# A change to a kernel

A Trainium2 kernel in raw Bass for eight cores. Each change is traced through the code before it is run; then its result is given, and at the end why.

## The inputs

From the reference program:

~~~python
kernel_name = 'mk_decoder_preln_d2_seqx_r8_15be74'
~~~

The reference program's inputs, by name, type and shape, before any split over the cores:

~~~text
x: float32 [4, 256, 256]
ctx_1024: float32 [4, 256, 128]
L0_attn_w_q: float32 [256, 256]
L0_attn_w_k: float32 [256, 256]
L0_attn_w_v: float32 [256, 256]
L0_attn_w_o: float32 [256, 256]
L0_xattn_in_proj_w: float32 [256, 128]
L0_xattn_conv_w: float32 [256, 1, 4]
L0_xattn_conv_b: float32 [256]
L0_xattn_x_proj_w: float32 [40, 256]
L0_xattn_dt_proj_w: float32 [256, 8]
L0_xattn_dt_proj_b: float32 [256]
L0_xattn_A_log: float32 [256, 16]
L0_xattn_D: float32 [256]
L0_ffn_c_fc: float32 [256, 1024]
L0_ffn_c_proj: float32 [256, 1024]
L1_attn_key: float32 [2, 256, 256]
L1_attn_value: float32 [2, 256, 256]
L1_attn_Wqkv: float32 [768, 256]
L1_attn_Wproj: float32 [256, 256]
L1_attn_bproj: float32 [256]
L1_xattn_Wq: float32 [256, 2048]
L1_xattn_Wk: float32 [128, 2048]
L1_xattn_Wv: float32 [128, 2048]
L1_xattn_Wo: float32 [2048, 256]
L1_xattn_gq: float32 [128]
L1_xattn_gk: float32 [128]
L1_ffn_wg: float32 [32, 256]
L1_ffn_w1: float32 [32, 256, 96]
L1_ffn_v1: float32 [32, 256, 96]
L1_ffn_w2: float32 [32, 96, 256]
~~~

## The kernel

This version passes the check below. Parts that the changes do not touch are left out, as marked.

~~~python
from contextlib import ExitStack
import concourse.bass as bass
from concourse import mybir
F32 = mybir.dt.float32
BF16 = mybir.dt.bfloat16
I32 = mybir.dt.int32
F32R = mybir.dt.float32r
ALU = mybir.AluOpType
ACT = mybir.ActivationFunctionType
AX = mybir.AxisListType
P = 128
B, S, D = 4, 256, 256
T = B * S // P
KD = D // P
TOK = B * S
CD = 128
H, HD = 16, 16
NS, DR, TAPS = 16, 8, 4
CSEG = S + TAPS - 1
F = 1024
KF = F // P
NCORES = 8
OH = H // B
OW = OH * HD
WAC = 3 * OW
XH, XD = 16, 128
XW = XH * XD
E, EF, TOPK = 32, 96, 8
GE = 4
NG = E // GE
GW = GE * EF
GT = GW // P
EPS = 1e-5
SBANKS = (0, 1)
DECAY_BANKS = (3, 6)
PAIRS = P // (2 * HD)
WO_BANKS = (4, 5, 0, 1)
GATED_BANKS = (0, 1, 4, 5)
CONTEXT_BANKS = ((6, 7), (2, 3))
# ... lines 40 to 45 stand in the diff
ROOT_FACTOR = ROOT_PART ** 5 * 3 / 8
NEG = -1e30
CPC = TAPS + 3 + NS
CREDIT = 4
class Own:
    def __init__(self, eng, sem):
        self.eng, self.sem, self.n = eng, sem, 0
    def __call__(self, ins):
        ins.then_inc(self.sem, 1)
        self.n += 1
        self.eng.wait_ge(self.sem, self.n)
def decoder(nc, a, out, b_scratch):
    with ExitStack() as ctx:
        def sb(name, shape, dt=F32):
# ... lines 60 to 62 left out
        bank = [ctx.enter_context(nc.psum_tensor(f"bank{i}", [P, 512], F32)) for i in range(8)]
# ... lines 64 to 76 left out
        mv = sb("mv", [P, T, 2])
        nv = sb("nv", [P, T])
        ny = sb("ny", [P, T])
        nt = sb("nt", [P, T])
# ... lines 81 to 83 left out
        QK = sb("QK", [P, 2, KD, TOK])
        QT, KT = QK[:, 0], QK[:, 1]
        ATTN = sb("ATTN", [P, 4224])
        V = ATTN[:, 0:2176].rearrange("p (t h d) -> p t h d", t=T, h=H)
# ... lines 88 to 91 left out
        rden = sb("rden", [P, 2, H])
# ... lines 93 to 102 left out
        CTXP = sb("CTXP", [P, B * CSEG])
        CTX = CTXP.rearrange("p (b l) -> p b l", b=B)
        CF = sb("CF", [P, KD, F])
        CPT = sb("CPT", [P, KF, D], BF16)
# ... lines 107 to 125 left out
        QS = CPT[:].rearrange("p k n -> p (k n)").bitcast(F32)[:, 0:B * P].rearrange("p (b q) -> p b q", b=B)
        ATO = sb("ATO", [P, B * OH, HD])
# ... lines 128 to 130 left out
        rdo = sb("rdo", [P, B * OH])
        VV = ATTN[:, 0:2 * XW].rearrange("p (t n) -> p t n", t=2)
        WKV = QK[:].rearrange("p a k n -> p (a k n)").rearrange("p (w n) -> p w n", w=2)
        KTC = QK[:].rearrange("p a k n -> p (a k n)").rearrange("p (h s) -> p h s", h=XH)
# ... lines 135 to 137 left out
        QO = X[:].rearrange("p t e -> p (t e)").rearrange("p (h b q) -> p h b q", h=OH, b=B)
# ... lines 139 to 156 left out
        CP = shared("CP", [P, KF, D])
# ... lines 158 to 163 left out
        inw = shared("inw", [P, KD, CD])
# ... lines 165 to 179 left out
        CFR = shared("CFR", [P, KD, F], F32R)
# ... lines 181 to 193 left out
        W2 = [w.rearrange("p (i e) -> p i e", e=D) for w in (W2A[:], CF[:].rearrange("p k n -> p (k n)"), KRAW[1])]
        together = (("inw", "pch_xpw"), ("own", "dtw"), ("wa", "wp", "bp", "gqk_wg"), ("we5", "we6"), ("w2_1", "w2_2"))
        group = {n: g for g in together for n in g}
        first = {n: group.get(n, (n,))[0] for n in a}
        whole = {n: 16 * len(group.get(n, (n,))) for n in a}
        load_sems = {n: sem(f"load_{n}") for n in a if first[n] == n}
        load = {n: load_sems[first[n]] for n in a}
# ... lines 201 to 204 left out
        def ev(name):
            if name not in names:
                names[name] = sem(name)
            return names[name]
# ... lines 209 to 213 left out
        def _(sp):
            def get(name, dst):
                sp.dma_start(dst, a[name]).then_inc(load[name], 16)
            get("inw", inw[:])
            get("pch_xpw", pch_xpw[:])
            get("x", X[:])
            get("ctxT", CTX[:, :, TAPS - 1:])
            get("w0", W0.rearrange("p k n -> p (k n)").rearrange("p (j k o) -> p j k o", j=4, k=KD))
            get("own", own_[:])
            get("dtw", dtw[3 * 2 * NS:, :])
            get("cf", CF[:])
            get("cp", CP[:])
            get("wa", WA[:])
            get("wp", WP[:])
            get("bp", bp[:])
            get("gqk_wg", gqk_wg[:])
            sp.wait_ge(ev("xd"), 2)
            sp.dma_start(b_scratch, XR[0:NS, :]).then_inc(ev("b_saved"), 16)
            sp.wait_ge(ev("b_saved"), 16)
            for n in range(NS):
                if n == 1:
                    sp.wait_ge(ev("dt_sum"), KD)
                if n >= len(BROWS):
# ... lines 237 to 244 stand in the diff
            get("wo", WO)
            sp.wait_ge(ev("pj_mm"), T)
            get("we4", WE[4])
            sp.wait_ge(ev("xn_t"), 8)
            get("we5", WE[5])
            get("we6", WE[6])
            sp.wait_ge(ev("kv_mm3"), 2)
            sp.wait_ge(ev("q_mm3"), 2)
            for g in range(4):
                get("we%d" % g, WE[g])
            get("w2_0", W2[0])
            sp.wait_ge(ev("s_mm3"), 8)
            get("we7", WE[7])
            sp.wait_ge(ev("kt_mm"), XH // 2)
            get("w2_1", W2[1])
            get("w2_2", W2[2])
            for name in load:
                sp.wait_ge(load[name], whole[name])
            sp.wait_ge(ev("x_final"), 1)
            sp.dma_start(out, XO[:]).then_inc(ev("stored"), 16)
            sp.wait_ge(ev("stored"), 16)
        @block.gpsimd
        def _(pool):
            own = Own(pool, own_p)
            pool.sem_inc(ev("y_acc"), CREDIT)
# ... lines 270 to 286 left out
            pool.wait_ge(load["inw"], whole["inw"])
            pool.wait_ge(load["pch_xpw"], whole["pch_xpw"])
# ... lines 289 to 294 left out
            def root(n, y, v):
                pool.wait_ge(ev("var"), n)
                pool.tensor_tensor(y, v, mhalf[:, 0:v.shape[-1]], ALU.pow).then_inc(ev("root"), 1)
            own(pool.memset(BC[:], 0.0))
            own(pool.tensor_tensor(comb[:], identf[:, 0:2 * NS], identf[:, 2 * NS:4 * NS], ALU.add))
            own(pool.tensor_tensor(comb[:], comb[:], identf[:, 4 * NS:6 * NS], ALU.add))
# ... lines 301 to 304 left out
            for j in range(4):
                pool.tensor_scalar(T2f[:, j * KD * D:(j + 1) * KD * D], W0f[:, j * KD * D:(j + 1) * KD * D],
                                   sw[:, j:j + 1], MAGIC, ALU.mult, ALU.add).then_inc(ev("w0_scaled"), 1)
# ... lines 308 to 313 left out
            for j in range(4):
                pool.tensor_scalar(W0T[:, j].rearrange("p k o -> p (k o)"), T2f[:, j * KD * D:(j + 1) * KD * D], -MAGIC,
                                   1.0, ALU.add, ALU.mult).then_inc(ev("w0t"), 1)
            pool.wait_ge(load["own"], whole["own"])
            for c in range(2):
                cs = slice(c * 512, c * 512 + 512)
# ... lines 320 to 328 left out
            def scan_inputs(m):
                n, half = m // 2, slice(m % 2 * 512, m % 2 * 512 + 512)
                pool.wait_ge(ev("b_row%d" % (n % len(BROWS))), 16 * (n // len(BROWS) + 1))
                if m >= 2:
                    pool.wait_ge(ev("scan"), CREDIT + 2 * (m - 2) + KD)
                pool.tensor_tensor(DBU[m % 2], DTU[:, :, half],
                                   BROWS[n % len(BROWS)][:, half].unsqueeze(1).broadcast_to([P, KD, 512]), ALU.mult
                                   ).then_inc(ev("dbu"), 1)
            def sum_states(m):
                pool.wait_ge(ev("cm"), CREDIT + m + 1)
                pool.wait_ge(ev("y_acc"), CREDIT + m)
                ys = Y[:, :, m % 2 * 512:m % 2 * 512 + 512]
                pool.tensor_tensor(ys, ys, PROD[:, m % 2].rearrange("p (k b) l -> p k (b l)", k=KD), ALU.add
                                   ).then_inc(ev("y_acc"), 1)
            pool.wait_ge(ev("dt_sum"), KD)
            half = slice(TOK // 2, TOK)
            pool.tensor_tensor(DTU[:, 0, half], DT[:, 0, half], U[:, 0, half], ALU.mult).then_inc(ev("dt_ready"), 1)
# ... lines 346 to 354 left out
            lo, hi = slice(0, T // 2), slice(T // 2, T)
            root(1, ny[:, lo], nv[:, lo])
            root(2, ny[:, hi], nv[:, hi])
            root(3, ny[:, lo], nv[:, lo])
            root(4, ny[:, hi], nv[:, hi])
            for i in range(T):
# ... lines 361 to 364 left out
                pool.tensor_scalar(QZ[:, i % 2, :], SQ[:, i % 2, :], -MAGIC, 1.0, ALU.add, ALU.mult
                                   ).then_inc(ev("qz"), 1)
                pool.wait_ge(ev("norm_root"), 1)
                t, q = i // 4, i % 4
                keys = KRAW[t][:, q * 512:q * 512 + 512].rearrange("p (h d) -> p h d", h=4)
                norms = rk[:, t * XH + 4 * q:t * XH + 4 * q + 4].unsqueeze(2).broadcast_to([P, 4, XD])
                pool.tensor_tensor(keys, keys, norms, ALU.mult).then_inc(ev("kn"), 1)
                if i == 5:
                    pool.wait_ge(ev("w_hi"), 1)
                    pool.tensor_tensor(WA2[1][:], WA[:], WA2[0][:].bitcast(F32), ALU.subtract).then_inc(ev("w_lo"), 1)
            root(5, ny[:, lo], nv[:, lo])
            root(6, ny[:, hi], nv[:, hi])
            root(7, ny[:, 0:1], nv[:, 0:1])
            root(8, ny[:, 0:1], nv[:, 0:1])
        @block.scalar
# ... lines 380 to 385 stand in the diff
            act.wait_ge(load["w0"], whole["w0"])
            for j in range(4):
                act.activation(U.rearrange("p k n -> p (k n)")[:, j * KD * D:(j + 1) * KD * D],
                               W0f[:, j * KD * D:(j + 1) * KD * D],
                               ACT.Abs, accum_out=absW[:, j:j + 1]).then_inc(ev("abs_w"), 1)
            act.wait_ge(ev("abs_w"), 4)
            act.wait_ge(load["cf"], whole["cf"])
            act.activation(U.rearrange("p k n -> p (k n)"), CF[:].rearrange("p k n -> p (k n)"), ACT.Abs,
                           accum_out=absW[:, 4:5]).then_inc(ev("abs_w"), 1)
            act.wait_ge(ev("abs_w"), 5)
            act.wait_ge(load["cp"], whole["cp"])
            act.activation(U.rearrange("p k n -> p (k n)"), CP[:].rearrange("p k n -> p (k n)"), ACT.Abs,
                           accum_out=absW[:, 5:6]).then_inc(ev("abs_w"), 1)
            act.wait_ge(ev("abs_w"), 6)
            for c in range(2):
                for k in range(KD):
                    act.wait_ge(ev("conv_mm"), 2 * c + k + 1)
                    act.activation(U[:, k, c * 512:c * 512 + 512], bank[4 + 2 * c + k][:], ACT.Silu,
# ... lines 404 to 410 left out
                for k in range(KD):
                    act.wait_ge(ev("dt_mm"), 2 * c + k + 1)
                    act.activation(T1[:, k, c * 512:c * 512 + 512], bank[5 + 2 * c - k][:], ACT.Abs,
                                   bias=pch[:, k, TAPS + 2:TAPS + 3]).then_inc(ev("dt_abs"), 1)
            act.wait_ge(ev("xq"), T)
            x_rows(0)
            act.wait_ge(ev("xq_t"), 1)
            act.activation(XQT[:, 0, :], bank[0][:].bitcast(BF16), ACT.Copy).then_inc(ev("xqt"), 1)
            x_rows(1)
            magnitudes(0)
            for c in range(2):
                act.wait_ge(ev("sbc_mm"), c + 1)
                act.activation(SBC[:, c * 512:c * 512 + 512], bank[2 + c][:], ACT.Copy).then_inc(ev("sbc"), 1)
# ... lines 424 to 429 stand in the diff
                act.wait_ge(ev("qk_mm0"), 4 + i + 1)
# ... lines 431 to 438 stand in the diff
                    t = 2 * i + j
                    ins = act.activation(V[:, t, :, 0:HD], bank[2 + i][:, j * D:(j + 1) * D].rearrange(
                        "p (h d) -> p h d", h=H), ACT.Copy, scale=co[:, t:t + 1])
                ins.then_inc(ev("v_out0"), 1)
            def exponentials(b, u):
                g, nk = H * b + u, 1 + u % 2
                act.wait_ge(ev("mx0"), g + 1)
                act.wait_ge(ev("t_mm0"), CREDIT + g - 1)
                sbank = bank[SBANKS[u % len(SBANKS)]]
                for j in range(2):
                    ins = act.activation(PR[:, u % 2, j, 0:nk * P], sbank[:, j * S:j * S + nk * P], ACT.Exp,
                                         bias=mx[:, u % 4, j:j + 1])
                ins.then_inc(ev("exp0"), 1)
            def probs_out(b, u):
                g, nk = H * b + u, 1 + u % 2
                act.wait_ge(ev("t_mm0"), CREDIT + g + 1)
                act.wait_ge(ev("o_mm0"), CREDIT + g - 1)
                act.activation(PT[:, u % 2, :, 0:nk, :], bank[2][:].rearrange(
                    "p (j k q) -> p j k q", j=2, k=2)[:, :, 0:nk, :], ACT.Copy).then_inc(ev("pt0"), 1)
            def decay(m):
                half = slice(m % 2 * 512, m % 2 * 512 + 512)
                for k in range(KD):
                    act.wait_ge(ev("scan"), CREDIT + 2 * m + k - 1)
                    act.activation(DECAY[k][:].rearrange("p (b l) -> p b l", b=2)[:, :, 1:],
                                   DT[:, k, half].rearrange("p (b l) -> p b l", b=2)[:, :, 1:],
                                   ACT.Exp, scale=A2[:, k, m // 2:m // 2 + 1]).then_inc(ev("da"), 1)
# ... lines 465 to 471 left out
            def key_rows(n):
                b, hp = n // (H // 2), n % (H // 2)
                if n % (H // 2 * 2) == 0:
                    act.wait_ge(ev("k_out"), 2 + b)
                if n >= PAIRS:
                    act.wait_ge(ev("s_mm0"), CREDIT + 2 * (n - PAIRS) + 2)
                act.activation(KM[:, hp % PAIRS, :], KT[:, hp // PAIRS, b * S:(b + 1) * S], ACT.Copy,
                               scale=own_[:, 8 + hp % PAIRS:9 + hp % PAIRS]).then_inc(ev("km"), 1)
            key_rows(0)
            key_rows(1)
            act.wait_ge(ev("a_neg"), 1)
            act.wait_ge(ev("dt_ready"), 2)
            decay(0)
            for g in range(H * B):
                exponentials(g // H, g % H)
                if g >= 1:
                    probs_out((g - 1) // H, (g - 1) % H)
                if g % 2 == 0 and g // 2 + 2 < H // 2 * B:
                    key_rows(g // 2 + 2)
                if g % 2 == 0 and g:
# ... lines 492 to 498 stand in the diff
                               ).then_inc(ev("ck_out"), 1)
                act.wait_ge(ev("ck_out"), u + 1)
                for j in range(4):
                    h = 4 * q + j
                    ins = act.activation(sqj[:, j % 2, j // 2 * XD:(j // 2 + 1) * XD], KRAW[t][:, h * XD:(h + 1) * XD],
# ... lines 504 to 521 stand in the diff
                act.wait_ge(ev("ln1"), half + 1)
# ... lines 523 to 532 stand in the diff
                    act.wait_ge(ev("xn_t"), 4 * (L - 2) + n + 1)
                    act.activation(XN2[0][:, n % 2, n // 2 * 512:n // 2 * 512 + 512], bank[XN_BANKS[L][n]][:], ACT.Copy
                                   ).then_inc(ev("xn_hi"), 1)
            act.wait_ge(ev("gated"), B)
            for u in range(4, 7):
                context(u)
            high(2, 0)
            context(7)
            for i in range(T + 2):
                if i == 3:
                    act.wait_ge(load["wa"], whole["wa"])
                    act.activation(WA2[0][:], WA[:], ACT.Copy).then_inc(ev("w_hi"), 1)
                if i < T:
                    act.wait_ge(ev("fc_mm"), i + 1)
                    if i >= 2:
                        act.wait_ge(ev("qz"), i - 1)
                    for c in range(2):
                        ins = act.activation(RL[:, i % 2, c * 512:c * 512 + 512], bank[2 * (i % 2) + c][:], ACT.Relu,
                                             scale=swi[:, 4:5])
                    ins.then_inc(ev("relu"), 1)
                    act.wait_ge(ev("relu"), i + 1)
                    act.activation(SQ[:, i % 2, :], RL[:, i % 2, :], ACT.Square).then_inc(ev("square"), 1)
                    if i == 0:
                        high(2, 1)
                if i >= 2:
                    t = i - 2
                    act.wait_ge(ev("qz_t"), t + 1)
                    if t >= 2:
# ... lines 561 to 566 stand in the diff
                act.activation(KTC[:, 2 * p:2 * p + 2, :].rearrange("p h s -> p (h s)"), bank[KT_BANKS[p]][:], ACT.Copy,
                               scale=g2[:]).then_inc(ev("kt_out"), 1)
            high(3, 0)
            for p in range(XH // 4):
                cross_keys_out(p)
            high(3, 1)
            for c in range(2):
                act.wait_ge(ev("kv_mm3"), c + 1)
                act.activation(KV3[:, c * 512:c * 512 + 512], bank[4 + c][:], ACT.Copy).then_inc(ev("kv_out3"), 1)
            def own_exp(u):
                act.wait_ge(ev("mx3"), u + 1)
                if u >= 2:
                    act.wait_ge(ev("t_mm3"), u - 1)
                for j in range(2):
                    ins = act.activation(PR[:, u % 2, j, :], bank[1 + u % 3][:, j * S:(j + 1) * S], ACT.Exp,
# ... lines 582 to 604 left out
            def cross_exp(p):
# ... lines 606 to 608 left out
                for j in range(2):
                    h = 2 * p + j
                    ins = act.activation(PR[:, p % 2, j, :], bank[(2, 3, 0)[p % 3]][:, j * S:(j + 1) * S], ACT.Exp,
# ... lines 612 to 617 left out
                act.activation(PT[:, p % 2], bank[4 + p % 2][:].rearrange("p (j k q) -> p j k q", j=2, k=2), ACT.Copy
                               ).then_inc(ev("cross_pt"), 1)
            def cross_heads_out(p):
                act.wait_ge(ev("cross_o_mm"), p + 1)
                if p >= 2:
                    act.wait_ge(ev("cross_y_mm"), p - 1)
                act.activation(OT[:, p % 2].rearrange("p j q -> p (j q)"), bank[6 + p % 2][:, 0:2 * P], ACT.Copy
                               ).then_inc(ev("cross_ot"), 1)
            for p in range(XH // 2 + 2):
                if p < XH // 2:
                    cross_exp(p)
                if 1 <= p <= XH // 2:
                    cross_probs_out(p - 1)
                if p >= 2:
# ... lines 632 to 637 stand in the diff
                    act.wait_ge(ev("moe_h"), g - 1)
                act.activation(SG[:, g % 2, :], bank[2 + 2 * (g % 2)][:, 0:GW], ACT.Silu).then_inc(ev("moe_sg"), 1)
            def hidden_out(g):
                act.wait_ge(ev("moe_t_mm"), g + 1)
                if g >= 2:
                    act.wait_ge(ev("moe_y_mm"), g - 1)
                act.activation(HT3[:, g % 2, :], bank[6 + g % 2][:, 0:GW], ACT.Copy).then_inc(ev("moe_ht"), 1)
            for g in range(NG + 1):
                if g < NG:
                    silu(g)
                if g >= 1:
                    hidden_out(g - 1)
        @block.vector
        def _(dve):
            own = Own(dve, own_v)
            def inverse_root(src, mul, add, out_scale, v, y, t, i):
                c = (ROOT_FACTOR * out_scale) ** -2
                own(dve.tensor_scalar(v, src, mul * c, add * c, ALU.mult, ALU.add))
                own(dve.tensor_scalar(i, v.bitcast(I32), 1, None, ALU.arith_shift_right))
                own(dve.tensor_scalar(y.bitcast(I32), i, -1.0, float(ROOT_BITS), ALU.mult, ALU.add))
                own(dve.tensor_tensor(t, y, y, ALU.mult))
                own(dve.scalar_tensor_tensor(t, t, -1.0, v, ALU.mult, ALU.mult))
                own(dve.scalar_tensor_tensor(y, t, ROOT_STEP1, y, ALU.add, ALU.mult))
                own(dve.tensor_tensor(t, y, y, ALU.mult))
                own(dve.scalar_tensor_tensor(t, t, -1.0, v, ALU.mult, ALU.mult))
                own(dve.scalar_tensor_tensor(t, t, ROOT_STEP2[0], t, ALU.add, ALU.mult))
                return dve.scalar_tensor_tensor(y, t, ROOT_STEP2[1], y, ALU.add, ALU.mult)
            def sums(tiles):
                for t in tiles:
                    ins = dve.bn_stats(stats[:, t, :], X[:, t, :])
                own(ins)
                for t in tiles:
                    ins = dve.bn_aggr(mv[:, t, :], stats[:, t, :])
                own(ins)
            def variance(n, v, src):
                dve.tensor_scalar(v, src, EPS, None, ALU.add).then_inc(ev("var"), 1)
                dve.wait_ge(ev("root"), n)
            def deviations(n, tiles):
                ts = slice(tiles[0], tiles[-1] + 1)
                variance(n, nv[:, ts], mv[:, ts, 1])
            def normalise(event, tiles):
                for t in tiles:
                    dve.tensor_scalar(XN[:, t, :], X[:, t, :], mv[:, t, 0:1], ny[:, t:t + 1], ALU.subtract, ALU.mult
                                      ).then_inc(ev(event), 1)
            halves = (range(T // 2), range(T // 2, T))
            def quantise(src):
                own(dve.tensor_reduce(am[:], src[:], AX.X, ALU.max, apply_absolute_value=True))
                own(dve.tensor_scalar(am[:], am[:], EPS, None, ALU.max))
# ... lines 686 to 688 left out
                for t in range(T):
                    ins = dve.tensor_scalar(src[:, t, :], src[:, t, :], sx[:, t:t + 1], MAGIC, ALU.mult, ALU.add)
# ... lines 691 to 697 left out
            for name in ("cm", "scan", "on0"):
                dve.sem_inc(ev(name), CREDIT)
            dve.wait_ge(load["x"], whole["x"])
            sums(range(T))
            own(inverse_root(mv[:, :, 1], 1.0, EPS, 1.0, nv[:], ny[:], nt[:], ni[:]))
            normalise("ln0", range(T))
            dve.wait_ge(ev("mean_mm"), 1)
            own(dve.tensor_scalar(swi[:, 0:4], bank[2][:, 0:4], 1.0 / (D * D), EPS, ALU.mult, ALU.max))
# ... lines 706 to 708 left out
            dve.wait_ge(load["own"], whole["own"])
# ... lines 710 to 714 left out
            def queries(i):
                dve.wait_ge(ev("qk_mm0"), i + 1)
                cs = slice(i // 2 * 512, i // 2 * 512 + 512)
                dve.scalar_tensor_tensor(QT[:, i % 2, cs], bank[i][:], cq[:, 0:1], SBC[:, cs], ALU.mult, ALU.mult
                                         ).then_inc(ev("q_raw"), 1)
            def b_and_c(c):
                cs = slice(c * 512, c * 512 + 512)
                dve.wait_ge(ev("xd"), c + 1)
                own(dve.tensor_copy(BCH[:, cs], XR[0:3 * 2 * NS, cs]))
                own(dve.scalar_tensor_tensor(BCF[:, cs], BCH[:, cs], cpart[:, 0:1], XR[0:3 * 2 * NS, cs],
                                             ALU.mult, ALU.add))
                own(dve.tensor_copy(BCH[:, cs], BCF[:, cs]))
                dve.scalar_tensor_tensor(BC[0:3 * 2 * NS, cs], BCH[:, cs], cpart[:, 1:2], BCF[:, cs], ALU.mult, ALU.add
                                         ).then_inc(ev("bc"), 1)
            def relu(c):
                for k in range(KD):
                    dve.wait_ge(ev("dt_abs"), 2 * c + k + 1)
                    dve.tensor_scalar(DT[:, k, c * 512:c * 512 + 512], bank[5 + 2 * c - k][:],
                                      pch[:, k, TAPS + 2:TAPS + 3], 0.0, ALU.add, ALU.max).then_inc(ev("dt_relu"), 1)
# ... lines 734 to 742 left out
            dve.tensor_scalar(T1, T2, 1.0, 1.0, ALU.add, ALU.subtract).then_inc(ev("dt_round"), 1)
# ... lines 744 to 750 left out
            for k in range(KD):
                ins = dve.tensor_tensor(DT[:, k], DT[:, k], T1[:, k], ALU.add)
            own(ins)
            for k in range(KD):
                dve.wait_ge(ev("dt_ln"), k + 1)
                dve.tensor_tensor(DT[:, k], DT[:, k], T3[:, k], ALU.add).then_inc(ev("dt_sum"), 1)
            dve.wait_ge(ev("dt_sum"), KD)
            half = slice(0, TOK // 2)
            dve.tensor_tensor(DTU[:, 0, half], DT[:, 0, half], U[:, 0, half], ALU.mult)
            dve.tensor_tensor(DTU[:, 1], DT[:, 1], U[:, 1], ALU.mult).then_inc(ev("dt_ready"), 1)
            def maxima(b, u):
                nk = 1 + u % 2
                sbank = bank[SBANKS[u % len(SBANKS)]]
                dve.wait_ge(ev("s_mm0"), CREDIT + H * b + u + 1)
                dve.tensor_reduce(mx[:, u % 4, :], sbank[:].rearrange("p (j k) -> p j k", j=2)[:, :, 0:nk * P],
                                  AX.X, ALU.max, negate=True).then_inc(ev("mx0"), 1)
            def scan(m):
                dve.wait_ge(ev("dbu"), m + 1)
                dve.wait_ge(ev("cm"), CREDIT + m)
                for k in range(KD):
                    dve.wait_ge(ev("da"), 2 * m + k + 1)
                    dve.tensor_tensor_scan(ST[:, k], DECAY[k][:], DBU[m % 2][:, k], 0.0, ALU.mult, ALU.add
                                           ).then_inc(ev("scan"), 1)
            def read_out(m):
                dve.wait_ge(ev("c_mm"), m + 1)
                dve.wait_ge(ev("scan"), CREDIT + 2 * m + KD)
                dve.wait_ge(ev("y_acc"), CREDIT + m - 1)
# ... lines 778 to 780 left out
            def attention_out(b, qt):
                dve.wait_ge(ev("o_mm0"), CREDIT + H * b + H - 1 + qt)
                if b == 0:
                    dve.wait_ge(ev("b_saved"), 16)
                o = bank[4 + qt][:, 0:H * (HD + 1)].rearrange("p (h d) -> p h d", h=H)
                own(dve.reciprocal(rden[:, qt], o[:, :, HD]))
                dve.tensor_tensor(ATT[:, 2 * b + qt, :].rearrange("p (h d) -> p h d", h=H), o[:, :, 0:HD],
                                  rden[:, qt].unsqueeze(2).broadcast_to([P, H, HD]), ALU.mult
                                  ).then_inc(ev("on0"), 1)
            def ahead(g):
                if g < H * B:
                    maxima(g // H, g % H)
            ahead(0)
            ahead(1)
            for m in range(2 * NS):
                ahead(2 * m + 2)
                scan(m)
                if m and 2 * m % H == 0:
                    attention_out(2 * m // H - 1, 0)
                ahead(2 * m + 3)
                read_out(m)
                if m and 2 * m % H == 0:
                    attention_out(2 * m // H - 1, 1)
            dve.wait_ge(ev("mean_mm"), 2)
            own(dve.tensor_scalar(swi[:, 4:6], bank[6][:, 4:6], 1.0 / (D * F), EPS, ALU.mult, ALU.max))
            dve.reciprocal(sw[:, 4:6], swi[:, 4:6]).then_inc(ev("scales"), 1)
            attention_out(B - 1, 0)
            attention_out(B - 1, 1)
            dve.wait_ge(ev("on0"), CREDIT + 2 * B)
# ... lines 810 to 815 stand in the diff
                    for j in range(2):
                        t = 2 * i + j
# ... lines 818 to 828 stand in the diff
            for b in range(B):
                dve.wait_ge(ev("sz"), 2 * b + 2)
                dve.tensor_tensor(gt[:, b], Y[:, :, b * S:(b + 1) * S], zs[:, b], ALU.mult
                                  ).then_inc(ev("gated"), 1)
            def add_gated(batches):
                for b in batches:
                    dve.wait_ge(ev("gated_t"), b + 1)
                    ins = dve.tensor_tensor(X[:, 2 * b:2 * b + 2, :], X[:, 2 * b:2 * b + 2, :],
                                            bank[GATED_BANKS[b]][:].rearrange("p (t e) -> p t e", t=2), ALU.add)
                own(ins)
            def low(L, half):
                for n in (2 * half, 2 * half + 1):
                    part = (slice(None), n % 2, slice(n // 2 * 512, n // 2 * 512 + 512))
                    dve.wait_ge(ev("xn_hi"), 4 * (L - 2) + n + 1)
                    dve.tensor_tensor(XN2[1][part], bank[XN_BANKS[L][n]][:], XN2[0][part].bitcast(F32), ALU.subtract
# ... lines 844 to 852 stand in the diff
            normalise("ln", halves[1])
            def root(src, out_scale, n, dst):
                inverse_root(src, 1.0 / XD, EPS, out_scale, src, dst, nwt[:, 0:n], nwi[:, 0:n]
                             ).then_inc(ev("norm_root"), 1)
            dve.wait_ge(load["gqk_wg"], whole["gqk_wg"])
            dve.tensor_tensor(g2[:], gqk[:, 0:1], gqk[:, 1:2], ALU.mult).then_inc(ev("g2"), 1)
            dve.wait_ge(ev("ssk"), 8)
            root(ssk[:], 1.0, 2 * XH, rk[:])
            for i in range(T + 3):
                if i < T:
                    dve.wait_ge(ev("relu"), i + 1)
                    own(dve.tensor_reduce(rm[:, i:i + 1], RL[:, i % 2, :], AX.X, ALU.max))
                    own(dve.tensor_scalar(rm[:, i:i + 1], rm[:, i:i + 1], rm[:, i:i + 1], EPS, ALU.mult, ALU.max))
# ... lines 866 to 868 left out
                    dve.tensor_scalar(SQ[:, i % 2, :], SQ[:, i % 2, :], rx[:, i:i + 1], MAGIC, ALU.mult, ALU.add
# ... lines 870 to 872 left out
                if i >= 3:
                    t = i - 3
                    if i == T:
                        dve.wait_ge(ev("ffn_out"), T // 2)
                        sums(halves[0])
                    elif i == T + 1:
                        deviations(5, halves[0])
                    elif i == T + 2:
                        normalise("ln", halves[0])
                    dve.wait_ge(ev("qz"), t + 1)
                    dve.wait_ge(ev("pj_mm"), t + 1)
                    dve.scalar_tensor_tensor(X[:, t, :], bank[6 + t % 2][:, 0:D], co2[:, t:t + 1], X[:, t, :],
                                             ALU.mult, ALU.add).then_inc(ev("ffn_out"), 1)
            dve.wait_ge(ev("ffn_out"), T)
            sums(halves[1])
            low(3, 0)
            deviations(6, halves[1])
            normalise("ln", halves[1])
            dve.wait_ge(load["own"], whole["own"])
            own(dve.tensor_scalar(XO[:], X[:, 0, :], own_[:, 0:1], None, ALU.mult))
            dve.scalar_tensor_tensor(XO[:], X[:, 1, :], own_[:, 1:2], XO[:], ALU.mult, ALU.add).then_inc(ev("own_x"), 1)
            dve.wait_ge(ev("own_x"), 1)
            low(3, 1)
            def own_queries(c):
                dve.wait_ge(ev("q_mm3"), c + 1)
                q = bank[6 + c][:].rearrange("p (b h n) -> p b h n", b=2, h=2)
                dst = QS[:, 2 * c:2 * c + 2, :]
                own(dve.tensor_scalar(dst, q[:, :, 0, :], own_[:, 0:1], None, ALU.mult))
                own(dve.scalar_tensor_tensor(dst, q[:, :, 1, :], own_[:, 1:2], dst, ALU.mult, ALU.add))
                for h in range(OH):
                    dve.tensor_scalar(QO[:, h, 2 * c:2 * c + 2], dst, own_[:, 2 + h:3 + h], None, ALU.mult
# ... lines 904 to 917 left out
            o = bank[4][:, 0:B * OH * (HD + 1)].rearrange("p (h d) -> p h d", h=B * OH)
            own(dve.reciprocal(rdo[:], o[:, :, HD]))
            dve.tensor_tensor(ATO[:], o[:, :, 0:HD], rdo[:].unsqueeze(2).broadcast_to([P, B * OH, HD]), ALU.mult
# ... lines 921 to 924 left out
            own(dve.tensor_tensor(XO[:], XO[:], bank[1][:, 0:D], ALU.add))
            def own_layernorm(xt_bank, n):
                own(dve.bn_stats(stats[:, 0, :], XO[:]))
                own(dve.bn_aggr(mv[:, 0, :], stats[:, 0, :]))
                variance(6 + n, nv[:, 0:1], mv[:, 0, 1:2])
                dve.tensor_scalar(XNO[:], XO[:], mv[:, 0, 0:1], ny[:, 0:1], ALU.subtract, ALU.mult
# ... lines 931 to 934 left out
            def query_norms(c):
                heads = slice(c * XH // 2, (c + 1) * XH // 2)
                dve.wait_ge(ev("sq_mm"), 2 * c + 2)
                own(dve.tensor_copy(ssq[:, heads], bank[c][:, heads]))
                root(ssq[:, heads], float(XD) ** -0.5, XH // 2, rs[:, heads])
# ... lines 940 to 962 left out
            own(dve.tensor_tensor(XO[:], XO[:], bank[1][:, 0:D], ALU.add))
# ... lines 964 to 966 left out
            dve.tensor_scalar(GL[:], bank[1][:, 0:E], gm[:, 0:1], None, ALU.add).then_inc(ev("gate_sub"), 1)
            dve.wait_ge(ev("gate_exp"), 1)
            own(dve.tensor_reduce(gm[:, 0:1], GS[:], AX.X, ALU.add))
# ... lines 970 to 974 left out
            own(dve.tensor_reduce(gm[:, 1:2], GS[:], AX.X, ALU.add))
# ... lines 976 to 986 left out
            dve.tensor_tensor(XO[:], XO[:], bank[0][:, 0:D], ALU.add).then_inc(ev("x_final"), 1)
        @block.tensor
        def _(pe):
# ... lines 990 to 995 left out
            for name in ("s_mm0", "t_mm0", "o_mm0"):
                pe.sem_inc(ev(name), CREDIT)
            pe.wait_ge(consts, 1)
            def keep_clock(n, b):
                for _ in range(n):
                    mm(bank[b][:], identb[:], identb[:].unsqueeze(1).broadcast_to([P, 4, P]))
            for k in range(KD):
                keep_clock((8, 1)[k], 3)
# ... lines 1004 to 1007 left out
            keep_clock(3, 3)
            pe.wait_ge(load["ctxT"], whole["ctxT"])
# ... lines 1010 to 1052 left out
            pe.wait_ge(load["dtw"], whole["dtw"])
# ... lines 1054 to 1078 left out
            def scores(b, u):
# ... lines 1080 to 1082 left out
                pe.wait_ge(ev("km"), H // 2 * b + hp + 1)
                if b % 2 == 0 and u == 0:
                    pe.wait_ge(ev("q_out0"), 2 + b)
                pe.wait_ge(ev("exp0"), CREDIT + H * b + u - len(SBANKS) + 1)
# ... lines 1087 to 1091 left out
                ins.then_inc(ev("s_mm0"), 1)
            def transposes(b, u):
                nk = 1 + u % 2
                pe.wait_ge(ev("exp0"), CREDIT + H * b + u + 1)
                pe.wait_ge(ev("pt0"), CREDIT + H * b + u)
# ... lines 1097 to 1101 left out
            def values(b, u):
                hp, qt = u // 2, u % 2
                nk = 1 + qt
                pe.wait_ge(ev("pt0"), CREDIT + H * b + u + 1)
                if hp == 0:
                    pe.wait_ge(ev("on0"), CREDIT + 2 * b - 1 + qt)
# ... lines 1108 to 1112 left out
                ins.then_inc(ev("o_mm0"), 1)
            def c_rows(m):
                pe.wait_ge(ev("cm"), CREDIT + m)
# ... lines 1116 to 1120 left out
            keep_clock(12, 0)
            scores(0, 0)
            scores(0, 1)
            pe.wait_ge(ev("v_out0"), 4)
            keep_clock(12, 2)
            for g in range(H * B):
                if g + 2 < H * B:
                    scores((g + 2) // H, (g + 2) % H)
                transposes(g // H, g % H)
                if g >= 1:
                    values((g - 1) // H, (g - 1) % H)
                if g % 2 == 0 and g:
                    c_rows(g // 2)
            pe.wait_ge(ev("abs_w"), 6)
            pe.wait_ge(ev("scan"), CREDIT + 2 * KD * NS)
# ... lines 1136 to 1154 stand in the diff
            pe.wait_ge(ev("xqt"), 4)
            for i in range(4):
                for j in range(2):
                    t = 2 * i + j
                    for k in range(KD):
# ... lines 1160 to 1166 stand in the diff
                pe.wait_ge(ev("gated"), b + 1)
                for l in range(2):
                    for k in range(KD):
                        ins = pe.transpose(bank[GATED_BANKS[b]][:, l * D + k * P:l * D + (k + 1) * P],
                                           gt[:, b, k, l * P:(l + 1) * P], identf[:])
                ins.then_inc(ev("gated_t"), 1)
            def transpose_xn(L, half):
                for k in range(KD):
                    n = 2 * half + k
                    for t in range(4):
                        if k == 0:
                            pe.wait_ge(ev("ln"), T * (L - 2) + 4 * half + t + 1)
                        ins = pe.transpose(bank[XN_BANKS[L][n]][:, t * P:(t + 1) * P],
                                           XN[:, 4 * half + t, k * P:(k + 1) * P], identf[:])
# ... lines 1181 to 1184 left out
            for u in range(4, 7):
                context(u)
            transpose_xn(2, 0)
            context(7)
            pe.wait_ge(ev("ck_out"), 7)
            keep_clock(8, 6)
            pe.wait_ge(ev("ffn_w"), 2)
            for i in range(T + 3):
                if i < T:
# ... lines 1194 to 1197 left out
                    for c in range(2):
                        for k in range(KD):
                            for j in range(2):
                                ins = mm(bank[2 * (i % 2) + c][:], XN2[j][:, k, i * P:(i + 1) * P],
                                         CFR[:, k, c * 512:c * 512 + 512], k + j == 0, k + j == KD)
# ... lines 1203 to 1215 left out
                if i >= 3:
# ... lines 1217 to 1222 left out
                    for k in range(KF):
                        ins = mm(bank[6 + t % 2][:, 0:D], HT[:, t % 2, k, :], CPT[:, k, :], k == 0, k == KF - 1)
# ... lines 1225 to 1242 left out
            for c in range(2):
                split_ready(3, 4 * c)
                for name, first, cols in (("kv_mm3", 4, slice(OW, 3 * OW)), ("q_mm3", 6, slice(0, 2 * OW))):
# ... lines 1246 to 1300 left out
            pe.wait_ge(load["wp"], whole["wp"])
# ... lines 1302 to 1315 left out
            pe.wait_ge(load["wq"], whole["wq"])
# ... lines 1317 to 1379 left out
            pe.wait_ge(load["wo"], whole["wo"])
# ... lines 1381 to 1389 left out
            keep_clock(14, 4)
            own_transpose(2, bank[0])
            pe.wait_ge(load["gqk_wg"], whole["gqk_wg"])
# ... lines 1393 to 1395 left out
            def gate_up(g):
                pe.wait_ge(load["we%d" % g], whole["we%d" % g])
# ... lines 1398 to 1410 left out
            def down(g):
                pe.wait_ge(ev("moe_ht"), g + 1)
                for j in range(GT):
                    i = GT * g + j
                    if i % 8 == 0:
                        pe.wait_ge(load["w2_%d" % (i // 8)], whole["w2_%d" % (i // 8)])
# ... lines 1417 to 1426 left out
                if g >= 1:
                    down(g - 1)
def kernel(**inputs):
    import numpy as np
    import concourse.bacc as bacc
    from concourse.bass_utils import run_bass_kernel_spmd
    v = {k: np.asarray(x) for k, x in inputs.items()}
    def rows(w, tiles):
        return w.reshape(tiles, P, -1).transpose(1, 0, 2)
    w0 = np.stack([rows(v["L0_attn_w_" + j].T, KD) for j in "qkvo"], axis=1)
    chan = np.concatenate([v["L0_xattn_conv_w"][:, 0, :], v["L0_xattn_conv_b"][:, None], v["L0_xattn_D"][:, None],
                           v["L0_xattn_dt_proj_b"][:, None], v["L0_xattn_A_log"]], axis=1)
    xp = v["L0_xattn_x_proj_w"].T
# ... lines 1440 to 1445 stand in the diff
        "pch_xpw": rows(np.concatenate([chan] + 3 * [xp[:, DR:]] + [xp[:, :DR]], axis=1), KD),
        "dtw": v["L0_xattn_dt_proj_w"].T,
        "cf": rows(v["L0_ffn_c_fc"], KD),
        "cp": rows(v["L0_ffn_c_proj"].T, KF),
        "bp": v["L1_attn_bproj"][None, :],
# ... lines 1451 to 1457 stand in the diff
    shared |= {"w2_%d" % i: w2[i] for i in range(3)}
    shared = {n: np.ascontiguousarray(x) for n, x in shared.items()}
    wqkv = v["L1_attn_Wqkv"].reshape(OH, B, 3, HD, D)
    wproj = v["L1_attn_Wproj"].T.reshape(B, OW, D)
    row = np.arange(P)
    pairs = (row[:, None] // (2 * HD) == np.arange(PAIRS)).astype(np.float32)
    cores = []
    for core in range(NCORES):
        batch, half = divmod(core, 2)
        order = [(batch + i) % B for i in range(B)]
        wq, wk, wv = (wqkv[:, batch, j].reshape(OW, D).T for j in range(3))
        own = np.zeros((P, 8), np.float32)
        own[:, half] = 1
# ... lines 1471 to 1474 left out
        cores.append({
            "x": rows(v["x"][order].reshape(TOK, D), T),
            "ctxT": v["ctx_1024"][order].transpose(2, 0, 1),
            "wa": rows(np.concatenate([wq, wk, wv], axis=1), KD),
            "wp": rows(wproj[order].reshape(D, D), KD),
            "own": np.concatenate([own, pairs], axis=1),
        })
    cores = [shared | {n: np.ascontiguousarray(x) for n, x in c.items()} for c in cores]
# ... lines 1483 to 1490 left out
    return np.concatenate([r.results[c]["out_dram"] for c in range(NCORES)]).reshape(B, S, D)
~~~

## The check

Each version is built for the chip and then run in the instruction-level simulator with its race detector on. The run must end, and the outputs must be finite and agree with the reference within bounds. A version can fail by a data race, a semaphore race, a deadlock, NaN or inf, wrong values, a read of memory that it has not written, or a refusal by the build. The simulator fills memory that was never written with NaN and refuses most reads of bytes that still belong to an earlier tile. The race detector takes semaphore waits and drains, with what follows from them, as order. Queue order serves between TensorE's matmuls and transposes, except in the row-tile case below; on another engine it does not order a compute instruction's write after an earlier compute instruction's read, whatever the distance. It also counts as data races, when nothing orders them, two engines on one PSUM bank and 32-partition quadrant, reads included; two matmuls from different row tiles of one tiling mode into one bank and quadrant; and two Pool instructions in which different Q7 cores both read or both write the same 16 partitions, the cores being counted from each operand's start partition. A wait on an engine's compute instruction covers its earlier compute instructions. Most reads of SBUF or PSUM bytes last written under another tensor's name are refused, padding included.

## Change 1, to the kernel above

~~~diff
--- before.py
+++ after.py
@@ -40,6 +40,7 @@
 KT_BANKS = (4, 5, 4, 5, 2, 3, 2, 3)
 XN_BANKS = {2: (0, 1, 6, 7), 3: (0, 1, 2, 3)}
 MAGIC = 1.5 * 2.0 ** 23
+UNITS = ((0, 0), (0, 2), (1, 0), (1, 2), (0, 1), (0, 3), (1, 1), (1, 3))
 ROOT_BITS = 0x5F1FFFF9
 ROOT_STEP1, ROOT_PART = 2.38924456, 0.703952253
 ROOT_STEP2 = (10 / (3 * ROOT_PART ** 2), 5 / ROOT_PART ** 4)
@@ -237,8 +238,10 @@
                     sp.wait_ge(ev("dbu"), 2 * (n - len(BROWS)) + 2)
                 sp.dma_start(BROWS[n % len(BROWS)], b_scratch[n:n + 1, :].broadcast_to([P, TOK])
                              ).then_inc(ev("b_row%d" % (n % len(BROWS))), 16)
-            sp.wait_ge(ev("s_mm0"), CREDIT + 16 * B)
-            get("wkv", WKV)
+            parts = QK[:].rearrange("p a k (b n) -> p (a k) b n", b=B)
+            for name, batches in (("wkv_a", slice(0, B - 1)), ("wkv_b", slice(B - 1, B))):
+                sp.wait_ge(ev("s_mm0"), CREDIT + H * batches.stop)
+                get(name, parts[:, :, batches, :])
             sp.wait_ge(ev("gated_t"), B)
             get("wq", WQ[:])
             sp.wait_ge(ev("qz"), T)
@@ -380,6 +383,7 @@
         def _(act):
             for name in ("exp0", "pt0"):
                 act.sem_inc(ev(name), CREDIT)
+            act.preload_act_table(ACT.Silu)
             for k in range(KD):
                 act.wait_ge(ev("tap_t"), k + 1)
                 act.activation(TAPT[:, k].rearrange("p j n -> p (j n)"), bank[k][:], ACT.Copy).then_inc(ev("tapt"), 1)
@@ -424,6 +428,7 @@
             magnitudes(1)
             act.wait_ge(ev("dt_abs"), 4)
             act.wait_ge(ev("w0t"), 4)
+            act.preload_act_table(ACT.Exp)
             act.activation(T2, T1, ACT.Exp, scale=-1.0).then_inc(ev("dt_exp"), 1)
             act.activation(A2[:], pch[:, :, TAPS + 3:], ACT.Exp).then_inc(ev("a_exp"), 1)
             for i in range(4):
@@ -431,8 +436,10 @@
                 act.activation(KT[:, i % 2, i // 2 * 512:i // 2 * 512 + 512], bank[i][:], ACT.Copy, scale=swi[:, 1:2]
                                ).then_inc(ev("k_raw"), 1)
             act.wait_ge(ev("dt_exp"), 1)
+            act.preload_act_table(ACT.Ln)
             for k in range(KD):
                 act.activation(T3[:, k, :], T2[:, k, :], ACT.Ln, bias=onesf[:, 0:1]).then_inc(ev("dt_ln"), 1)
+            act.preload_act_table(ACT.Exp)
             def values_out(i):
                 act.wait_ge(ev("v_mm0"), i + 1)
                 for j in range(2):
@@ -492,7 +499,7 @@
                     decay(g // 2)
             probs_out(B - 1, H - 1)
             def context(u):
-                t, q = u // 4, u % 4
+                t, q = UNITS[u]
                 act.wait_ge(ev("cv_mm"), u + 1)
                 act.activation(VV[:, t, q * 512:q * 512 + 512], bank[CONTEXT_BANKS[u % 2][1]][:], ACT.Copy)
                 act.activation(KRAW[t][:, q * 512:q * 512 + 512], bank[CONTEXT_BANKS[u % 2][0]][:], ACT.Copy
@@ -504,18 +511,22 @@
                                          ACT.Square, accum_out=ssk[:, t * XH + h:t * XH + h + 1])
                 ins.then_inc(ev("ssk"), 1)
                 act.wait_ge(ev("ssk"), u + 1)
+            act.preload_act_table(ACT.Silu)
+            act.wait_ge(ev("o_mm0"), CREDIT + 16 * B)
+            context(0)
             act.wait_ge(ev("scales"), 2)
             for raw, j in ((CP, 5), (CF, 4)):
                 act.activation(raw[:], raw[:], ACT.Copy, scale=sw[:, j:j + 1], bias=MAGIC).then_inc(ev("ffn_scaled"), 1)
-            act.wait_ge(ev("o_mm0"), CREDIT + 16 * B)
-            context(0)
             act.wait_ge(ev("xq_t"), 3)
             act.activation(XQT[:, 0, :], bank[0][:].bitcast(BF16), ACT.Copy).then_inc(ev("xqt"), 1)
-            for n, (raw, dst) in enumerate(((CP, CPT), (CF, CFR))):
+            context(1)
+            def ternary(n):
+                raw, dst = ((CP, CPT), (CF, CFR))[n]
                 act.wait_ge(ev("ffn_scaled"), n + 1)
                 if n == 1:
                     act.wait_ge(ev("ffn_w"), 1)
                 act.activation(dst[:], raw[:], ACT.Sign, bias=minus_magic[:]).then_inc(ev("ffn_w"), 1)
+            ternary(0)
             def gates(half):
                 if half == 0:
                     act.wait_ge(ev("y_acc"), CREDIT + 32)
@@ -523,10 +534,10 @@
                 for t in range(half * T // 2, (half + 1) * T // 2):
                     act.activation(T2.rearrange("p k n -> p (k n)")[:, t * D:(t + 1) * D], X[:, t, :], ACT.Silu,
                                    scale=ny[:, t:t + 1], bias=nt[:, t:t + 1]).then_inc(ev("sz"), 1)
-            context(1)
             gates(0)
+            ternary(1)
+            gates(1)
             context(2)
-            gates(1)
             context(3)
             def high(L, half):
                 for n in (2 * half, 2 * half + 1):
@@ -561,6 +572,7 @@
                         act.wait_ge(ev("pj_mm"), t - 1)
                     act.activation(HT[:, t % 2].rearrange("p k n -> p (k n)"), bank[4 + t % 2][:].bitcast(BF16),
                                    ACT.Copy).then_inc(ev("ht"), 1)
+            act.preload_act_table(ACT.Exp)
             act.wait_ge(ev("g2"), 1)
             def cross_keys_out(p):
                 act.wait_ge(ev("kt_mm"), p + 1)
@@ -632,6 +644,7 @@
                     cross_heads_out(p - 2)
             act.wait_ge(ev("gate_sub"), 1)
             act.activation(GS[:], GL[:], ACT.Exp).then_inc(ev("gate_exp"), 1)
+            act.preload_act_table(ACT.Silu)
             def silu(g):
                 act.wait_ge(ev("moe_gu_mm"), g + 1)
                 if g >= 2:
@@ -810,6 +823,11 @@
             quantise(ATT)
             own(dve.tensor_scalar(co[:], si[:], swi[:, 3:4], None, ALU.mult))
             xqt_high(4)
+            def shift_rows(half, tiles):
+                ts = slice(tiles[0], tiles[-1] + 1)
+                dve.wait_ge(ev("root"), half + 1)
+                dve.scalar_tensor_tensor(nt[:, ts], mv[:, ts, 0], -1.0, ny[:, ts], ALU.mult, ALU.mult
+                                         ).then_inc(ev("ln1"), 1)
             for tiles in halves:
                 for i in range(tiles[0] // 2, tiles[-1] // 2 + 1):
                     dve.wait_ge(ev("wo_mm"), i + 1)
@@ -818,11 +836,13 @@
                         ins = dve.scalar_tensor_tensor(X[:, t, :], bank[WO_BANKS[i]][:, j * D:(j + 1) * D],
                                                        co[:, t:t + 1], X[:, t, :], ALU.mult, ALU.add)
                 own(ins)
+                if tiles[0]:
+                    shift_rows(0, halves[0])
                 sums(tiles)
-                deviations(1 + tiles[0] // (T // 2), tiles)
                 ts = slice(tiles[0], tiles[-1] + 1)
-                dve.scalar_tensor_tensor(nt[:, ts], mv[:, ts, 0], -1.0, ny[:, ts], ALU.mult, ALU.mult
-                                         ).then_inc(ev("ln1"), 1)
+                dve.tensor_scalar(nv[:, ts], mv[:, ts, 1], EPS, None, ALU.add).then_inc(ev("var"), 1)
+                if tiles[0]:
+                    shift_rows(1, halves[1])
             zs = T2.rearrange("p k n -> p (k n)").rearrange("p (b k l) -> p b k l", b=B, k=KD)
             gt = T1.rearrange("p k n -> p (k n)").rearrange("p (b k l) -> p b k l", b=B, k=KD)
             dve.wait_ge(ev("y_acc"), CREDIT + 32)
@@ -844,9 +864,10 @@
                                       ).then_inc(ev("xn_lo"), 1)
             add_gated(range(B // 2))
             sums(halves[0])
-            deviations(3, halves[0])
+            dve.tensor_scalar(nv[:, 0:T // 2], mv[:, 0:T // 2, 1], EPS, None, ALU.add).then_inc(ev("var"), 1)
+            add_gated(range(B // 2, B))
+            dve.wait_ge(ev("root"), 3)
             normalise("ln", halves[0])
-            add_gated(range(B // 2, B))
             sums(halves[1])
             deviations(4, halves[1])
             low(2, 0)
@@ -1136,19 +1157,22 @@
             mm(bank[6][:, 4:6], onesf[:], absW[:, 4:6]).then_inc(ev("mean_mm"), 1)
             values(B - 1, H - 1)
             def context(u):
-                t, q = u // 4, u % 4
+                t, q = UNITS[u]
                 if u == 0:
+                    pe.wait_ge(load["wkv_a"], whole["wkv_a"])
                     pe.wait_ge(ev("scales"), 2)
                     pe.wait_ge(ev("cm"), CREDIT + 32)
                 elif u > 1:
                     pe.wait_ge(ev("ck_out"), u - 1)
+                if u == 4:
+                    pe.wait_ge(load["wkv_b"], whole["wkv_b"])
                 rows = CTX[:, 0, TAPS - 1 + t * P:TAPS - 1 + (t + 1) * P]
                 for w in range(2):
                     ins = mm(bank[CONTEXT_BANKS[u % 2][w]][:], rows, WKV[:, w, q * 512:q * 512 + 512])
                 ins.then_inc(ev("cv_mm"), 1)
-            pe.wait_ge(load["wkv"], whole["wkv"])
             context(0)
             pe.wait_ge(ev("pt0"), CREDIT + H * B)
+            context(1)
             keep_clock(5, 2)
             transpose_xq(T)
             keep_clock(4, 2)
@@ -1160,7 +1184,7 @@
                         ins = mm(bank[WO_BANKS[i]][:, j * D:(j + 1) * D], XQT[:, k, t * P:(t + 1) * P], W0T[:, 3, k, :],
                                  k == 0, k == KD - 1)
                 ins.then_inc(ev("wo_mm"), 1)
-            for u in range(1, 4):
+            for u in range(2, 4):
                 context(u)
             gt = T1.rearrange("p k n -> p (k n)").rearrange("p (b k l) -> p b k l", b=B, k=KD)
             for b in range(B):
@@ -1440,6 +1464,7 @@
     w13 = np.stack([v["L1_ffn_" + j].transpose(1, 0, 2).reshape(KD, P, NG, GW) for j in ("w1", "v1")])
     we = w13.transpose(3, 2, 0, 1, 4)
     w2 = v["L1_ffn_w2"].reshape(3, NG * GT // 3, P, D).transpose(0, 2, 1, 3)
+    wkv = np.stack([v["L1_xattn_Wk"], v["L1_xattn_Wv"]], axis=1).reshape(CD, 2 * KD, B, -1)
     shared = {
         "w0": w0,
         "inw": rows(v["L0_xattn_in_proj_w"], KD),
@@ -1451,7 +1476,8 @@
         "gqk_wg": np.concatenate([v["L1_xattn_gq"][:, None], v["L1_xattn_gk"][:, None],
                                   rows(v["L1_ffn_wg"].T, KD).reshape(P, KD * E)], axis=1),
         "wq": rows(v["L1_xattn_Wq"], KD),
-        "wkv": np.stack([v["L1_xattn_Wk"], v["L1_xattn_Wv"]], axis=1),
+        "wkv_a": wkv[:, :, 0:B - 1],
+        "wkv_b": wkv[:, :, B - 1:],
         "wo": v["L1_xattn_Wo"].reshape(XH, XD, D).transpose(1, 0, 2),
     }
     shared |= {"we%d" % g: we[g] for g in range(NG)}
~~~

### Trace

1. The diff in order.
   - `UNITS`: new order of the (t, q) pairs.
   - SP: `wkv` becomes `wkv_a` and `wkv_b`, DMAs into QK.
   - ACT: seven `preload_act_table` calls.
   - ACT: `context(u)` takes `UNITS`; `context(0)` moves before the scaling, `context(1)` after the XQT copy; `ternary` is split around `gates`, and `gates(1)` goes before `context(2)`.
   - DVE: `shift_rows`, `var`/`root`/`ln1` order, nv, ny, nt, mv.
   - DVE: `add_gated(2..3)` moves before the third root's wait.
   - PE: `context` waits on the two loads, and `context(1)` moves before `keep_clock(5, 2)`, banks 2 and 3.
   - Host: `wkv` is reshaped and split.

2. Shapes of the split. QK is [128, 2, 2, 1024]; `parts` is [128, 4, 4, 256]. `wkv_a` gets [128, 4, 3, 256], `wkv_b` [128, 4, 1, 256]. The host array [128, 2, 2048] reshaped to (128, 4, 4, 256) gives the same two shapes. In WKV, column n of w is k*1024 + b*256 + r. q=0 is k=0, b 0 and 1; q=2 is k=1, b 0 and 1; q=1 and q=3 are b 2 and 3. The first four `UNITS` use q 0 and 2, so only `wkv_a`; the last four need both, and `if u == 4` waits for `wkv_b`. The values land where they are read.

3. Does `wkv_a` overwrite Q or K in use? SP waits `s_mm0` at CREDIT + H*3 = 4 + 48. Scores of batches 0 to 2 are then complete, and each waited for `km`, so the KT reads of `key_rows` for those batches are done too. Batch 3 lives in columns 768:1024 of each row group, which `wkv_a` does not name. `wkv_b` waits for 4 + 64. `q_out0` at 4 and `k_out` at 4 are met before batch 2's scores, so QT and KT writes are also complete. Each load has its own semaphore and whole = 16. This closes.

4. DVE reordering. Low half: nv lo is written, `var` 1; Pool `root(1)` writes ny lo. In the high pass `shift_rows(0, ...)` waits `root` 1 and gives `ln1` 1; `sums` and `var` 2 follow, then `shift_rows(1, ...)` waits `root` 2 and gives `ln1` 2. ACT's `gates(half)` wait `ln1` at half + 1, which agrees. Is mv lo rewritten under a read? `own` in `sums(halves[1])` is waited on after `shift_rows(0)`, and `own` in `add_gated` follows `shift_rows(1)`; each covers the earlier reads.

5. Third root. `var` 3 is raised after `sums(halves[0])`; Pool then rewrites ny lo. Its old readers are `shift_rows(0)`, already covered, and ACT's `gates(0)`, covered since DVE waited `sz` at 8 before gating. `add_gated(2..3)` touches only X tiles 4 to 7, whose gate reads are in the same `sz` count. `dve.wait_ge(ev("root"), 3)` precedes `normalise`. `deviations(4, ...)` rewrites nv hi after `root` 2 was waited on. Nothing is open.

6. ACT order. `ternary(0)` waits `ffn_scaled` 1 and `ternary(1)` waits 2 and `ffn_w` 1; the same engine raised these earlier. PE context 2 waits `ck_out` 1 and context 3 waits `ck_out` 2, both raised by ACT copies that need no later PE work, so no cycle shows. `context(2)` now writes KRAW[1] and VV tile 1 before `gated` has reached B. The aliases of KRAW lie in lines left out, so this point is not decided. The preloads add no memory operand.

7. PE, banks of the moved unit. `CONTEXT_BANKS[1]` is (2, 3). The printed sequence is `context(0)`, `pe.wait_ge(ev("pt0"), CREDIT + H * B)`, `context(1)`, `keep_clock(5, 2)`, `transpose_xq(T)`, `keep_clock(4, 2)`. Before `context(1)`, bank 2's last PT copy is done (`pt0` 68) and bank 3, a decay bank, is free by the `scan` wait. Thus the write into the banks is in order.

8. What happens to bank 2 afterwards? `context(1)` puts the keys product, w=0, in bank 2 and the values in bank 3, and raises `cv_mm` to 2. `keep_clock(5, 2)` is next on the queue: `mm(bank[b][:], identb[:], ...)` with b=2 writes all 512 columns of bank 2, five times. No wait stands between. The ACT reader is `act.activation(KRAW[t][...], bank[CONTEXT_BANKS[u % 2][0]][:], ACT.Copy)` with u=1, bank 2. In the old order both clock keepers came before `context(1)`, so their output was free to be lost.

9. Does a wait put the ACT read before the keepers? ACT reaches `context(1)` only after `act.wait_ge(ev("xq_t"), 3)`. From the names, `xq_t` 3 would come from `transpose_xq(T)`, after `keep_clock(5, 2)`; its body is left out. If so, the first keeper has surely replaced the keys, and the wait orders it before the read. For `keep_clock(4, 2)` to be ordered after the read, PE could wait on `ck_out` 2 or on a later ACT compute instruction, but the next such wait is context 3's, well after. The following visible wait is `xqt` 4, also after the keeper, and ACT raises its `xqt` before the bank 2 read. So four full writes of bank 2 and ACT's read are unordered.

10. Is this a conflict by the chip's rules? The Trainium skill's PSUM page says that a TensorE write and a ScalarE read on one bank and quadrant need a semaphore between them, whatever the address. Here all four quadrants and the same bytes are shared. TensorE's queue order serves only between the matmuls, not against ACT.

11. Weighing. The split load, root order and gate order hold where printed; the KRAW alias is unseen. The certain fault is bank 2: keep-clock matmuls follow `context(1)` with nothing ordering them against ACT's copy to KRAW. It also spoils the keys for (0, 2), but the race detector should report the unordered PSUM access before any comparison of outputs. The forecast is a data race on bank 2.

Verdict before the run: it fails with a data race (chance of passing: 3 in 100).

### Result

The version failed with a data race.

~~~text
PsumBankConflict: PSUM bank conflict (core 0): Activation READ(bank2) and the earlier PE WRITE(bank2) both use PSUM bank 2, partitions 0-31, and nothing orders them: the earlier instruction is PE instruction #821 and engine Activation is only synchronized with PE instructions through #809.
Prior Instruction I-4057 :  PE Matmult out=[dt.float32@bank2_set:[[512, 128], [1, 512]]] in=[dt.bfloat16@identb_set:[[128, 128], [0, 4], [1, 128]], dt.bfloat16@identb_set:[[128, 128], [1, 128]]] start_tensor_calc=True stop_tensor_calc=True tile_size=(128, 128) tile_position=(0, 0) 
Current Instruction I-1252 : ACT Activation out=[dt.float32@QTC_set+1024:[[2048, 128], [1, 512]]] in=[dt.float32@bank2_set:[[512, 128], [1, 512]], 0, 1, 0] func=ActivationFunctionType.Copy  update:S[ck_out]++1
~~~

## Trying a fix

Steps 8 to 10 found this fault: PE #821 is a full-width clock keeper on bank2, Activation is synchronized only through #809, and its copy raising ck_out reads that bank. The repair puts both keepers before context(1)'s products; moving context(1) down does that without another wait.

~~~diff
--- before.py
+++ after.py
@@ -1173,8 +1173,8 @@
             context(0)
             pe.wait_ge(ev("pt0"), CREDIT + H * B)
-            context(1)
             keep_clock(5, 2)
             transpose_xq(T)
             keep_clock(4, 2)
+            context(1)
             pe.wait_ge(ev("xqt"), 4)
             for i in range(4):
~~~

Both keepers now precede context(1) on TensorE's queue, so cv_mm 2 covers them and the keys stay in bank 2. Unit 1 still runs before the wo matmuls, as the change wanted. ACT waits xq_t 3 before cv_mm 2, and neither needs its own context(1) first, so no cycle appears. The remaining risk is the early context(2) write to KRAW[1], whose aliases are in left-out lines. Chance of passing: 83 in 100.

The patched version failed with a data race.

~~~text
RaceCondition: Single-core race (core 0)
WRITE(Y) without proper synchronization with prior op READ(Y) which is DVE instruction #317, but this WRITE is only synchronized with DVE instructions through #316.
Prior Instruction I-2332 : DVE TensorTensor wait:S[sz]>=2 out=[dt.float32@da_mem_set:[[2048, 128], [1, 512]]] in=[dt.float32@Y_set:[[2048, 128], [1024, 2], [1, 256]], dt.float32@PROD_set:[[2048, 128], [1, 512]]] op=AluOpType.mult  update:S[gated]++1
Current Instruction I-1277 : ACT Activation out=[dt.float32@Y_set:[[2048, 128], [1, 512]]] in=[dt.float32@bank6_set:[[512, 128], [1, 512]], 0, 1, 0] func=ActivationFunctionType.Copy  update:S[ck_out]++1
~~~

### A second try, on top of the first

The bank 2 conflict is gone; the first patch held, and a second fault that it hid now shows. ACT's copy from bank6 into Y is unordered against DVE #317, the b=0 gating multiply, while ACT is synchronized only through #316. Bank 6 receives the keys of even units. Since `UNITS` makes unit 2 the pair (1, 0), `context(2)` writes KRAW[1], which the message shows to be Y, before `act.wait_ge(ev("gated"), B)`. The old units 1 to 3 all had t=0. Units 2 and 3 write columns 0:512 and 1024:1536, that is batches 0 and 1 of both k rows. DVE reads those for b=0 and b=1, so the repair needs `gated` at 2 before `context(2)`. The same wait covers `context(3)`. Waiting for B would be more than these columns need, and the later units already have it.

~~~diff
--- before.py
+++ after.py
@@ -538,4 +538,5 @@
             ternary(1)
             gates(1)
+            act.wait_ge(ev("gated"), 2)
             context(2)
             context(3)
~~~

With gated at 2, both DVE reads of the overwritten columns are complete; batches 2 and 3 use other columns. The wait adds no cycle: the second gating needs sz 4, which ACT raises in gates(0), before the wait. The wo matmuls it follows need no ck_out above 1. VV tile 1 lies in ATTN, whose other aliases are partly left out, and a third hidden fault there is the main risk. Chance of passing: 86 in 100.

The patched version passed the check.

The runs confirm both patches: the run after the first patch no longer reports bank 2, and the last passes; the patched version was not run on a chip. It cures both faults. It gives up `context(1)` ahead of the keepers and the start of `context(2)` before two gatings. The wait on `gated` was not run without the first patch. That `KRAW[1]` lies on `Y` is inferred from the bank and unit order, its definition being left out.

## Why change 1 failed

Two engines on one PSUM bank and quadrant need a semaphore between them, by the check and the Trainium skill's PSUM page. Before the change both keepers preceded `context(1)` on TensorE's queue. A chip would be harmed: the page describes a collision error and wrong reads, and the first keepers likely overwrite the keys anyway.

The second fault is a write after a read across two engines, which also needs a semaphore. Here `act.wait_ge(ev("gated"), B)` stood before every tile 1 unit; the new `UNITS` put (1, 0) and (1, 2) ahead of it. A chip is exposed there too: the engines run in parallel, so keys could replace `Y` before the gating reads it.

The trace in hindsight. The forecast of a data race on bank 2 was right. Step 8 decided it, with step 9 ruling out a wait for the last four keepers. That the reported matmul belongs to `keep_clock(4, 2)` is likely.

Step 9 took the `xq_t` increment inside `transpose_xq(T)` from its name; the finding on the last four keepers does not need it. Step 6 noticed that tile 1 is written before `gated` has reached B, but left the point undecided. The run after the first patch decided it: this was a second race, now on `Y`. The patched version keeps the new `UNITS` and waits for `gated` at 2, which covers the columns that units 2 and 3 write.

To carry over. When a matmul whose result another engine must still read is moved ahead of clock-keeping matmuls, compare the bank numbers and find the semaphore wait that puts the read before the keepers. When units are reordered, check that each still follows the wait that guarded the memory it writes.
